# A change to a kernel

A Trainium2 kernel in raw Bass. Each change is traced through the code before it is run; then its result is given, and at the end why.

## The inputs

From the reference program:

~~~python
kernel_name = 'mk_decoder_preln_d2_seqx_r4_5f604c'
~~~

The reference program's inputs, by name, type and shape:

~~~text
x: float32 [8, 512, 256]
ctx_1024: float32 [8, 512, 256]
L0_attn_Wqkv: float32 [256, 768]
L0_attn_conv_w: float32 [256, 16, 4]
L0_attn_conv_b: float32 [256]
L0_attn_null_k: float32 [1, 1, 256]
L0_attn_null_v: float32 [1, 1, 256]
L0_attn_W_out: float32 [256, 256]
L0_attn_b_out: float32 [256]
L0_xattn_Wq: float32 [256, 256]
L0_xattn_bq: float32 [256]
L0_xattn_Wk: float32 [256, 256]
L0_xattn_bk: float32 [256]
L0_xattn_Wv: float32 [256, 256]
L0_xattn_bv: float32 [256]
L0_xattn_Wo: float32 [256, 256]
L0_xattn_bo: float32 [256]
L0_ffn_clip_x: float32 [1]
L0_ffn_clip_down: float32 [1]
L0_ffn_w_gate: float32 [704, 256]
L0_ffn_w_up: float32 [704, 256]
L0_ffn_w_down: float32 [256, 704]
L1_attn_Wq: float32 [256, 256]
L1_attn_Wk: float32 [256, 256]
L1_attn_Wv: float32 [256, 256]
L1_attn_Wo: float32 [256, 256]
L1_attn_lq1: float32 [16]
L1_attn_lk1: float32 [16]
L1_attn_lq2: float32 [16]
L1_attn_lk2: float32 [16]
L1_xattn_Wq: float32 [256, 256]
L1_xattn_Wk: float32 [256, 256]
L1_xattn_Wv: float32 [256, 256]
L1_ffn_w_gate: float32 [704, 256]
L1_ffn_w_up: float32 [704, 256]
L1_ffn_w_down: float32 [256, 704]
~~~

## The kernel

This version passes the check below. Parts that the changes do not touch are left out, as marked.

~~~python
from contextlib import ExitStack
import math
import numpy as np
import concourse.bass as bass
from concourse import mybir
ALU = mybir.AluOpType
ACT = mybir.ActivationFunctionType
AX = mybir.AxisListType
F32 = mybir.dt.float32
BF16 = mybir.dt.bfloat16
I32 = mybir.dt.int32
UPTO = 9
P = 128
B, S, D = 8, 512, 256
TT = S // P
HT = TT // 2
KT = D // P
# ... lines 18 to 29 left out
F = 704
FT = -(-F // P)
FR = [min(P, F - P * i) for i in range(FT)]
QMAX = 127.0
ROUND = 1.5 * 2 ** 23
def at(start, n):
    return bass.DynSlice(start, n)
# ... lines 37 to 41 left out
RING, PT_RING = 3, 6
# ... lines 43 to 50 left out
        self.sem, self.per = sem, per
    def at(self, turn, k):
        return turn * self.per + k
class Stage(ExitStack):
# ... lines 55 to 63 left out
    sem = nc.alloc_semaphore(name)
# ... lines 65 to 68 left out
def build(nc, ins, out, upto=99):
    with ExitStack() as ctx:
        x = ctx.enter_context(nc.sbuf_tensor("x", [P, NX, D], F32))
        mean_rstd = ctx.enter_context(nc.sbuf_tensor("mean_rstd", [P, NX, 2], F32))
        peak = ctx.enter_context(nc.sbuf_tensor("peak", [P, 2], F32))
        ident = ctx.enter_context(nc.sbuf_tensor("ident", [P, P], F32))
        ident16 = ctx.enter_context(nc.sbuf_tensor("ident16", [P, P], BF16))
        half = ctx.enter_context(nc.sbuf_tensor("half", [P, 32], F32))
        ones = ctx.enter_context(nc.sbuf_tensor("ones", [P, P], F32))
        banks = [ctx.enter_context(nc.psum_tensor(f"bank{i}", [P, 512], F32)) for i in range(8)]
        parts_dram = nc.dram_tensor("parts_dram", [B, 3, D, 2 * S], BF16, kind="Internal").ap()
# ... lines 80 to 88 stand in the diff
            g[name] = ctx.enter_context(nc.sbuf_tensor("f_" + name, [P, tiles, n], F32))
        if UPTO > 4:
            retention(nc, ins, g)
        if UPTO > 5:
# ... lines 93 to 95 left out
def store(nc, out, g):
    with ExitStack() as ctx:
        stored = ctx.enter_context(nc.semaphore("stored"))
        block = ctx.enter_context(nc.Block())
        @block.sync
        def _(sp):
            sp.dma_start(tiles_of(out), g["x"][:, :, :]).then_inc(stored, 16)
            sp.wait_ge(stored, 16)
def load_shared(nc, ctx, ins, g):
    ident, ident16, half, ones = g["ident"], g["ident16"], g["half"], g["ones"]
    with ExitStack() as c:
        ident_in = c.enter_context(nc.semaphore("ident_in"))
        block = c.enter_context(nc.Block())
        @block.sync
        def _(sp):
            sp.dma_start(ident[:, :], ins["ident"]).then_inc(ident_in, 16)
        @block.gpsimd
        def _(pool):
            pool.memset(half[:, :], -0.5)
            pool.memset(ones[:, :], 1.0)
        @block.vector
        def _(dve):
            dve.memset(g["peak"][:, :], 0.0)
            dve.wait_ge(ident_in, 16)
            dve.tensor_copy(ident16[:, :], ident[:, :])
def layer0_mixing(nc, ins, g):
    x, mean_rstd, peak = g["x"], g["mean_rstd"], g["peak"]
    ident, ident16, half, ones, pb, parts_dram = (g[k] for k in ("ident", "ident16", "half", "ones", "banks", "parts_dram"))
    with Stage(nc) as ctx:
        def sb(name, shape, dt=F32):
            return ctx.enter_context(nc.sbuf_tensor(name, shape, dt))
        def sem(name, per=1):
            return Tally(owned(nc, ctx, name), per)
# ... lines 129 to 167 left out
        odd = sb("odd", [P, KT, S // 2])
        z = sb("z", [P, HT, D])
        z_mid = sb("z_mid", [1, NCOS])
# ... lines 171 to 176 stand in the diff
        eps_done, eps2_done = sem("eps_done"), sem("eps2_done")
        rstd_done, rstd2_done = sem("rstd_done"), sem("rstd2_done")
        xh_done = sem("xh_done", 1)
# ... lines 180 to 228 left out
        def turns(eng, turn):
            turn(0, 0)
            turn(1, 1)
            with eng.Fori(0, (B - 4) // 2) as i:
# ... lines 233 to 247 left out
        block = ctx.enter_context(nc.Block())
        @block.sync
        def _(sp):
# ... lines 251 to 264 left out
            def turn(b, par, peeled=True):
                first, _, _, last = ends(b, peeled)
                if not last:
                    stack(b + 1, 1 - par)
                if not first:
                    sp.wait_ge(xa_done.sem, xa_done.at(b - 1, 2))
# ... lines 271 to 276 stand in the diff
        @block.gpsimd
        def _(pool):
            def root(b, n, aggr, eps_done, rstd_done):
                root_steps(pool, mv[:, n], var_eps[:, n], rstd[:, n], half, b, aggr, eps_done, rstd_done, pool_passed)
            def add_bias(b):
                xr = x[:, bass.ds(b * TT, TT), :]
                pool.tensor_tensor(xr, xr, bvo[:, :].unsqueeze(1).broadcast_to([P, TT, D]), ALU.add).then_inc(bias_added.sem, 1)
            def mask(b):
                for u in range(H0):
# ... lines 286 to 288 left out
                    pool.affine_select(out=p, in_=p, pattern=[[1, S]], compare_op=ALU.is_ge, fill=0.0, base=1,
                                       channel_multiplier=-CF).then_inc(masked.sem, 1)
            def turn(b, par, peeled=True):
                first, second, before_last, last = ends(b, peeled)
                if not (first or second):
                    root(b - 2, 1, aggr2, eps2_done, rstd2_done)
                if not (before_last or last):
# ... lines 296 to 301 stand in the diff
            for p in range(2):
                pool.wait_ge(set_up.sem, p + 3)
                pool.memset(ks[p][ROWS:ROWS + 2, :, :], 1.0).then_inc(set_up.sem, 1)
# ... lines 305 to 362 left out
            def turn(b, par, peeled=True):
                first, _, _, last = ends(b, peeled)
                copy_ntop(b)
                if not last:
                    columns(b + 1)
                    parts(b + 1)
                if not first:
                    copy_ot(b - 1)
                if not last:
                    copy_vt(b + 1)
                if not first:
                    copy_z(b - 1)
                exponentials(b)
# ... lines 376 to 383 left out
        def _(pe):
# ... lines 385 to 390 left out
            def project_qk(b, first=False):
# ... lines 392 to 399 left out
                for f in range(KT):
                    dst = pb[2][:, NK0 * f:NK0 * (f + 1)]
# ... lines 402 to 407 left out
            def project_v(b):
                for f in range(KT):
                    dst = pb[3][:, NK0 * f:NK0 * (f + 1)]
# ... lines 411 to 422 left out
            def row_chunk(b, par, n):
# ... lines 424 to 430 left out
                for i in range(heads_at[t]):
                    dst = pb[3 + n % 2][:, nk * i:nk * (i + 1)]
# ... lines 433 to 440 left out
            def scores(b, par, u):
                if u >= RING:
                    pe.wait_ge(pt_done.sem, pt_done.at(b, u - RING + 1))
                dst = pb[u % RING][:, :]
                pe.matmul(dst, ks[par][:, u, 0:P], qs[par][:, u, :], start=True, stop=True).then_inc(st_done.sem, 1)
# ... lines 446 to 561 left out
        def _(dve):
# ... lines 563 to 577 left out
            def parts(b):
                def third_part(n):
                    dve.wait_ge(part2.sem, part2.at(b, n + 1))
                    dve.tensor_tensor(part_of(2, n), rest_of(n), part_of(1, n), ALU.subtract).then_inc(part3.sem, 1)
                for n in range(3):
                    dve.wait_ge(part1.sem, part1.at(b, n + 1))
                    dve.tensor_tensor(rest_of(n), projected(n), part_of(0, n), ALU.subtract).then_inc(rest_done.sem, 1)
# ... lines 585 to 591 left out
            def maximum(b, n):
# ... lines 593 to 595 left out
                dve.tensor_reduce(top[:, t, h0:h0 + nh],
                                  pb[3 + n % 2][:, 0:nk * nh].rearrange("p (h k) -> p h k", h=nh),
                                  AX.X, ALU.max).then_inc(max_done.sem, 1)
            def minus_maxima(b):
                dve.wait_ge(max_done.sem, max_done.at(b, len(chunks)))
                dve.tensor_scalar(ntop[:, :, 0:H0], top[:, :, :], -1.0, None, ALU.mult).then_inc(hi_done.sem, 1)
                dve.wait_ge(hi_done.sem, hi_done.at(b, 1))
                dve.scalar_tensor_tensor(ntop[:, :, H0:2 * H0], top[:, :, :], -1.0, ntop[:, :, 0:H0],
                                         ALU.mult, ALU.subtract).then_inc(ntop_done.sem, 1)
            def divide(b, n):
                dve.wait_ge(nd_turned.sem, nd_turned.at(b, n + 1))
                dve.reciprocal(rden[:, n % 2, :], pb[7][:, :].rearrange("p (a c) -> p a c", c=32)[:, :, DH0]).then_inc(rden_done.sem, 1)
                dve.wait_ge(rden_done.sem, rden_done.at(b, n + 1))
                dve.tensor_tensor(o[:, :, 64 * n:64 * (n + 1)].rearrange("p t (h d) -> p t h d", h=4),
                                  pb[7][:, :].rearrange("p (t h c) -> p t h c", t=TT, h=4)[:, :, :, 0:DH0],
                                  rden[:, n % 2, :].rearrange("p (t h) -> p t h", t=TT).unsqueeze(3).broadcast_to([P, TT, 4, DH0]),
                                  ALU.mult).then_inc(o_done.sem, 1)
            def fold(b):
                dve.wait_ge(ot_done.sem, ot_done.at(b, KT))
                last = S // 2
                dve.tensor_tensor(even[:, :, 1:last], ot[:, :, 1:last], ot[:, :, S - 1:last:-1], ALU.add).then_inc(folded.sem, 1)
                dve.tensor_tensor(odd[:, :, 1:last], ot[:, :, 1:last], ot[:, :, S - 1:last:-1], ALU.subtract).then_inc(folded.sem, 1)
                dve.tensor_copy(even[:, :, 0:last + 1:last], ot[:, :, 0:last + 1:last]).then_inc(folded.sem, 1)
                dve.tensor_copy(odd[:, :, 0:1], ot[:, :, 0:1]).then_inc(folded.sem, 1)
            def add_transform(b):
                dve.wait_ge(bias_added.sem, bias_added.at(b, 1))
                for m in range(TT):
# ... lines 623 to 625 left out
                    dve.tensor_tensor(xr, xr, f[:, 0:NCOS], ALU.add).then_inc(fft_step.sem, 1)
                    xr = x[:, b * TT + m, NCOS:D]
                    dve.tensor_tensor(xr, xr, f[:, NSIN:0:-1], ALU.add).then_inc(fft_step.sem, 1)
                    dve.wait_ge(fft_step.sem, fft_step.at(b, 4 * m + 2))
                    xr = x[:, b * TT + m, 1:NCOS - 1]
                    dve.tensor_tensor(xr, xr, f[:, NCOS:D], ALU.subtract).then_inc(fft_step.sem, 1)
                    xr = x[:, b * TT + m, NCOS:D]
                    dve.tensor_tensor(xr, xr, f[:, D - 1:NCOS - 1:-1], ALU.add).then_inc(fft_step.sem, 1)
            def add_cross(b):
                dve.wait_ge(fft_step.sem, fft_step.at(b, 4 * TT))
                for n in range(2):
# ... lines 637 to 639 left out
                    dve.tensor_tensor(xr, xr, pb[3 + n][:, :].rearrange("p (t n) -> p t n", t=2), ALU.add).then_inc(xa_added.sem, 1)
            def next_moments(b):
                dve.wait_ge(xa_added.sem, xa_added.at(b, 2))
                moments(b, 1, bn2, aggr2)
                for t in range(TT):
                    dve.tensor_reduce(ext[:, t, 0:1], x[:, b * TT + t, :], AX.X, ALU.max)
                    last = dve.tensor_reduce(ext[:, t, 1:2], x[:, b * TT + t, :], AX.X, ALU.min)
                last.then_inc(ext_done.sem, 1)
            def next_peak(b):
# ... lines 649 to 651 left out
                for i in range(2):
                    last = dve.tensor_tensor(ext[:, :, i], ext[:, :, i], mv[:, 1, :, 0], ALU.subtract)
                last.then_inc(ext_done.sem, 1)
                dve.wait_ge(ext_done.sem, ext_done.at(b, 2))
                dve.scalar_tensor_tensor(ext2[:, :], ext[:, :, 1], -1.0, ext[:, :, 0], ALU.mult, ALU.max).then_inc(ext_done.sem, 1)
                dve.wait_ge(ext_done.sem, ext_done.at(b, 3))
                dve.tensor_tensor(ext2[:, :], ext2[:, :], rstd[:, 1, :], ALU.mult).then_inc(ext_done.sem, 1)
                dve.wait_ge(ext_done.sem, ext_done.at(b, 4))
                dve.tensor_reduce(ext[:, 0, 0:1], ext2[:, :], AX.X, ALU.max).then_inc(ext_done.sem, 1)
# ... lines 661 to 666 left out
            def turn(b, par, peeled=True):
# ... lines 668 to 687 left out
                for u in range(H0):
                    if u in turn_after:
                        divide(b, turn_after[u])
                    if not last:
                        for n in chunks_after[u]:
# ... lines 693 to 698 stand in the diff
            normalise(0)
            dve.wait_ge(x_in.sem, 16)
            moments(1, 0, bn, aggr)
# ... lines 702 to 707 stand in the diff
            turns(dve, turn)
# ... lines 709 to 714 stand in the diff
            next_moments(B - 1)
            next_peak(B - 1)
def setup_layer0(nc, ins, g, wq, wck, wcv, wf, bf, wvo, bvo, kv_bias, null_row, cos_t, sin_t, cos_mid, mask_qk, first_in, x_in, tables_in):
    ones, pb = g["ones"], g["banks"]
    with ExitStack() as ctx:
        def sb(name, shape, dt=F32):
            return ctx.enter_context(nc.sbuf_tensor(name, shape, dt))
        def sem(name):
            return ctx.enter_context(nc.semaphore(name))
# ... lines 724 to 739 left out
        block = ctx.enter_context(nc.Block())
        @block.sync
        def _(sp):
            sp.dma_start(wkv_t[:, :, :, :], ins["wkv_t"]).then_inc(conv_in, 16)
            sp.dma_start(taps[:, :, :, :], ins["taps"]).then_inc(conv_in, 16)
            for dst, name in ((wout_t, "wout_t"), (four, "four"), (wv, "l0x_wv"), (wo_t, "l0x_wo_t")):
                sp.dma_start(dst[:, :, :], ins[name]).then_inc(rest_in, 16)
# ... lines 747 to 786 left out
        def _(dve):
            for w in range(2):
                for i in range(CF):
                    dst = (wck, wcv)[w]
                    dve.wait_ge(conv_folded, w * CF + i + 1)
                    dve.tensor_copy(dst[:, i, :, :], pb[w * CF + i][:, :].rearrange("p (k n) -> p k n", k=KT)).then_inc(copied, 1)
            dve.wait_ge(rest_in, 16 * 8)
            dve.tensor_copy(mask_qk[:, :], m1[:, :])
            for n, dst in enumerate((wf, wvo)):
                dve.wait_ge(folded, n + 1)
                dve.tensor_copy(dst[:, :, :], pb[n][:, :].rearrange("p (k n) -> p k n", k=KT))
            for n, dst in enumerate((bf, bvo)):
                dve.wait_ge(folded, n + 3)
                dve.tensor_copy(dst[:, :], pb[2 + n][0:(1, P)[n], 0:D])
def quantised_ffn(nc, ins, g):
    x, mean_rstd, peak, ident16, ones, pb = (g[k] for k in ("x", "mean_rstd", "peak", "ident16", "ones", "banks"))
    with Stage(nc) as ctx:
        def sb(name, shape, dt=F32):
            return ctx.enter_context(nc.sbuf_tensor(name, shape, dt))
        def sem(name, per=1):
            return Tally(owned(nc, ctx, name), per)
        h = sb("h", [P, FT, B * S])
        wg = sb("wg", [P, KT, F], BF16)
        wu = sb("wu", [P, KT, F], BF16)
        wd = sb("wd", [P, FT, D], BF16)
        sw = sb("sw", [P, 2, FT])
        sd = sb("sd", [P, D])
        level = sb("level", [P, 2, 2])
        rq = sb("rq", [P, NX])
        setup_quantised(nc, ins, g, wg, wu, wd, sw, sd, level, rq)
        with ExitStack() as inner:
            ctx2 = inner
            def sb(name, shape, dt=F32):
                return ctx2.enter_context(nc.sbuf_tensor(name, shape, dt))
# ... lines 821 to 825 left out
            scaled = sem("scaled", 2)
# ... lines 827 to 829 left out
            gate_done = sem("gate_done", FT)
            up_done = sem("up_done", FT)
            silu_done = sem("silu_done", FT)
# ... lines 833 to 839 stand in the diff
                turn(0, first=True)
                with eng.Fori(1, B - 1) as b:
                    turn(b)
                turn(B - 1, last=True)
            @block.gpsimd
            def _(pool):
                def scale_x(b, first=False):
                    if not first:
                        pool.wait_ge(rounded.sem, rounded.at(b - 1, 2))
                    pool.sem_inc(pool_passed2.sem, 1)
                    pool.tensor_tensor(xs[:, :, :], x[:, at(b * TT, TT), :],
                                       mean_rstd[:, at(b * TT, TT), 0].unsqueeze(2).broadcast_to([P, TT, D]),
                                       ALU.subtract).then_inc(scaled.sem, 1)
                    pool.wait_ge(scaled.sem, scaled.at(b, 1))
                    pool.sem_inc(pool_passed2.sem, 1)
                    pool.tensor_tensor(xs[:, :, :], xs[:, :, :], rq[:, at(b * TT, TT)].unsqueeze(2).broadcast_to([P, TT, D]),
                                       ALU.mult).then_inc(scaled.sem, 1)
                def turn(b, first=False, last=False):
# ... lines 858 to 864 stand in the diff
                    dve.wait_ge(scaled.sem, scaled.at(b, 2))
                    dve.tensor_scalar(xs[:, :, :], xs[:, :, :], ROUND, ROUND + QMAX, ALU.add, ALU.min).then_inc(rounded.sem, 1)
                    dve.wait_ge(rounded.sem, rounded.at(b, 1))
                    dve.tensor_scalar(xq[:, :, :], xs[:, :, :], ROUND - QMAX - 1, ROUND, ALU.max, ALU.subtract).then_inc(rounded.sem, 1)
                def largest(b, i):
                    dve.tensor_reduce(hmax[0:FR[i], i:i + 1], h[0:FR[i], i, bass.ds(b * S, S)], AX.X, ALU.max,
                                      apply_absolute_value=True).then_inc(hmax_done.sem, 1)
                def turn(b, first=False, last=False):
                    for i in range(FT):
                        n = FR[i]
# ... lines 875 to 878 left out
                        dve.scalar_tensor_tensor(h[0:n, i, bass.ds(b * S, S)], pb[5 + 2 * (i % 2)][0:n, :], sw[0:n, 1, i:i + 1],
                                                 gate[0:n, i % 2, :], ALU.mult, ALU.mult).then_inc(h_done.sem, 1)
# ... lines 881 to 887 left out
                    dve.wait_ge(hmax_done.sem, hmax_done.at(b, FT))
                    dve.tensor_reduce(hmax[:, FT:FT + 1], hmax[:, 0:FT], AX.X, ALU.max).then_inc(hmax_done.sem, 1)
                    dve.wait_ge(hmax_done.sem, hmax_done.at(b, FT + 1))
# ... lines 891 to 898 stand in the diff
            def _(pe):
                def turn_x(b):
                    pe.wait_ge(rounded.sem, rounded.at(b, 2))
# ... lines 902 to 906 left out
                def turn(b, first=False, last=False):
                    pe.wait_ge(xqt_done.sem, xqt_done.at(b, 1))
                    for i in range(FT):
                        n = FR[i]
# ... lines 911 to 922 left out
                pipelined(pe, turn)
            @block.scalar
            def _(act):
# ... lines 926 to 929 left out
                def turn(b, first=False, last=False):
                    for i in range(FT):
                        n = FR[i]
                        act.wait_ge(gate_done.sem, gate_done.at(b, i + 1))
                        if i >= 2:
                            act.wait_ge(h_done.sem, h_done.at(b, i - 1))
                        elif not first:
                            act.wait_ge(h_done.sem, h_done.at(b - 1, FT - 1 + i))
                        act.activation(gate[0:n, i % 2, :], pb[4 + 2 * (i % 2)][0:n, :], ACT.Silu, scale=sw[0:n, 0, i:i + 1])\
                           .then_inc(silu_done.sem, 1)
                    if not last:
                        copy_xqt(b + 1)
                act.activation(gate[:, 0, 0:1], ones[:, 0:1], ACT.Silu)
                copy_xqt(0)
                pipelined(act, turn)
        level_of(nc, ins, g, level, 1)
        with ExitStack() as inner:
            ctx3 = inner
            def sb(name, shape, dt=F32):
                return ctx3.enter_context(nc.sbuf_tensor(name, shape, dt))
# ... lines 950 to 971 left out
            def _(act):
# ... lines 973 to 977 left out
                def turn(b, par, first=False, last=False):
                    if not last:
                        scale_h(b + 1, 1 - par, early=first)
                    act.wait_ge(hclip.sem, hclip.at(b, 1))
                    act.activation(hq[:, par, :, :], hr[:, par, :, :], ACT.Copy, bias=-ROUND).then_inc(hq_done.sem, 1)
# ... lines 983 to 985 left out
            def _(dve):
                def add(b, par):
                    for n in range(2):
                        dve.wait_ge(down_done.sem, down_done.at(b, n + 1))
                        dve.tensor_tensor(y[:, n, :, :], pb[2 * par + n][:, :].rearrange("p (t n) -> p t n", t=2),
                                          sdh[:, :].unsqueeze(1).broadcast_to([P, 2, D]), ALU.mult).then_inc(y_done.sem, 1)
# ... lines 992 to 994 left out
                        dve.tensor_tensor(xr, xr, y[:, n, :, :], ALU.add).then_inc(added.sem, 1)
                def turn(b, par, first=False, last=False):
                    dve.wait_ge(hscaled.sem, hscaled.at(b, 1))
                    dve.tensor_scalar(hr[:, par, :, :], hr[:, par, :, :], ROUND + QMAX, ROUND - QMAX - 1, ALU.min, ALU.max)\
                       .then_inc(hclip.sem, 1)
                    if not first:
                        add(b - 1, 1 - par)
                dve.tensor_scalar(sdh[:, :], sd[:, :], level[:, 1, 0:1], None, ALU.mult).then_inc(sdh_done.sem, 1)
# ... lines 1003 to 1006 left out
            def _(pe):
                def turn(b, par, first=False, last=False):
                    pe.wait_ge(hq_done.sem, hq_done.at(b, 1))
                    for t in range(TT):
                        for i in range(FT):
                            n = FR[i]
                            done = pe.matmul(pb[2 * par + t // 2][:, D * (t % 2):D * (t % 2 + 1)], hq[0:n, par, i, P * t:P * (t + 1)],
                                             wd[0:n, i, :], start=i == 0, stop=i == FT - 1)
                        if t % 2:
                            done.then_inc(down_done.sem, 1)
                turns(pe, turn)
def level_of(nc, ins, g, level, n):
    with ExitStack() as ctx:
        clip = ctx.enter_context(nc.sbuf_tensor(f"clip{n}", [P, 1], F32))
        w = ctx.enter_context(nc.sbuf_tensor(f"level_work{n}", [P, 5], F32))
# ... lines 1022 to 1025 left out
        block = ctx.enter_context(nc.Block())
        @block.sync
        def _(sp):
            sp.dma_start(clip[:, :], ins["clip"][n]).then_inc(clip_in, 16)
        @block.scalar
        def _(act):
            act.wait_ge(clip_in, 16)
            act.activation(w[:, 0:1], clip[:, :], ACT.Exp, scale=-1.0).then_inc(exp_done, 1)
        @block.gpsimd
        def _(pool):
            pool.partition_all_reduce(w[:, 1:2], g["peak"][:, n:n + 1], P, bass.bass_isa.ReduceOp.max).then_inc(peak_all, 1)
        @block.vector
        def _(dve):
            dve.wait_ge(exp_done, 1)
            dve.tensor_scalar(w[:, 2:3], w[:, 0:1], 1.0, None, ALU.add).then_inc(step, 1)
            dve.wait_ge(step, 1)
            dve.reciprocal(w[:, 3:4], w[:, 2:3]).then_inc(step, 1)
            dve.wait_ge(step, 2)
            dve.wait_ge(peak_all, 1)
            dve.tensor_tensor(w[:, 4:5], w[:, 3:4], w[:, 1:2], ALU.mult).then_inc(step, 1)
            dve.wait_ge(step, 3)
            dve.tensor_scalar(level[:, n, 0:1], w[:, 4:5], 1.0 / QMAX, None, ALU.mult).then_inc(step, 1)
            dve.wait_ge(step, 4)
            dve.reciprocal(level[:, n, 1:2], level[:, n, 0:1]).then_inc(step, 1)
            dve.wait_ge(step, 5)
def setup_quantised(nc, ins, g, wg, wu, wd, sw, sd, level, rq):
    ident, ident16, ones, pb, mean_rstd = (g[k] for k in ("ident", "ident16", "ones", "banks", "mean_rstd"))
    level_of(nc, ins, g, level, 0)
    with ExitStack() as ctx:
        def sb(name, shape, dt=F32):
# ... lines 1056 to 1116 stand in the diff
                for k in range(KT):
                    dve.tensor_copy(dst[:, k, :], pb[2 * n + k][:, 0:F // 2].bitcast(BF16))
            dve.wait_ge(w_turned, 3)
            dve.tensor_copy(wd[:, 0:4, :], pb[4][:, :].bitcast(BF16).rearrange("p (i n) -> p i n", i=4))
            dve.tensor_copy(wd[:, 4, :], pb[5][:, 0:D // 2].bitcast(BF16))
            dve.tensor_copy(wd[0:FR[-1], 5, :], pb[5][0:FR[-1], D // 2:D].bitcast(BF16))
            dve.wait_ge(sd_done, 1)
            dve.tensor_copy(sd[:, :], pb[6][:, 0:D])
# ... lines 1125 to 1138 stand in the diff
                    c = D * (i % 4) + P * k
                    last = pe.transpose(pb[4 + i // 4][0:m, c // 2:(c + P) // 2].bitcast(BF16),
                                        q[2][:, k, P * i:P * i + m], ident16[:, :])
            last.then_inc(w_turned, 1)
            pe.wait_ge(diag_done, KT)
            for k in range(KT):
                last = pe.matmul(pb[6][:, P * k:P * (k + 1)], ones[:, :], diag[:, k, :], start=True, stop=True)
# ... lines 1146 to 1154 left out
def normalise_steps(dve, x, mv, rstd, xh, b, rstd_done, xh_done):
    dve.wait_ge(rstd_done.sem, rstd_done.at(b, 1))
    for t in range(TT):
        last = dve.tensor_scalar(xh[:, t, :], x[:, b * TT + t, :], mv[:, t, 0:1], rstd[:, t:t + 1], ALU.subtract, ALU.mult)
    last.then_inc(xh_done.sem, 1)
def root_steps(pool, mv, var_eps, rstd, half, b, aggr, eps_done, rstd_done, passed):
    pool.wait_ge(aggr.sem, aggr.at(b, TT))
    pool.sem_inc(passed.sem, 1)
    pool.tensor_scalar(var_eps[:, :], mv[:, :, 1], EPS, None, ALU.add).then_inc(eps_done.sem, 1)
    pool.wait_ge(eps_done.sem, eps_done.at(b, 1))
    pool.tensor_tensor(rstd[:, :], var_eps[:, :], half[:, 0:TT], ALU.pow).then_inc(rstd_done.sem, 1)
def differential_attention(nc, ins, g):
    x, ident, ident16, half, pb, parts_dram = (g[k] for k in ("x", "ident", "ident16", "half", "banks", "parts_dram"))
    with Stage(nc) as ctx:
        def sb(name, shape, dt=F32):
            return ctx.enter_context(nc.sbuf_tensor(name, shape, dt))
        def sem(name, per=1):
            return Tally(owned(nc, ctx, "d_" + name), per)
# ... lines 1173 to 1235 left out
        block = ctx.enter_context(nc.Block())
# ... lines 1237 to 1251 left out
            def turn(b, par, first, last):
                if not last:
                    stack(b + 1, 1 - par)
                    maxima(b + 1, 1 - par)
# ... lines 1256 to 1259 left out
        def _(pool):
            def root(b):
                root_steps(pool, mv, var_eps, rstd, half, b, aggr, eps_done, rstd_done, pool_passed)
            def rms_eps(b):
                pool.wait_ge(ms_done.sem, ms_done.at(b, 1))
                pool.sem_inc(pool_passed.sem, 1)
                pool.tensor_scalar(ms[:, :], ms[:, :], 1.0 / DV1, EPS, ALU.mult, ALU.add).then_inc(ms_eps.sem, 1)
# ... lines 1267 to 1282 left out
            def turn(b, par, first, last, ahead=True):
                if not last and ahead:
                    root(b + 2)
                if not first:
                    rms_eps(b - 1)
                    for i in range(3):
                        rms_root(b - 1, i)
                mask(b, first)
# ... lines 1291 to 1355 left out
            def turn(b, par, first, last):
                copy_ntop(b)
                copy_v(b)
                if not last:
                    columns(b + 1)
                if not first:
                    square(b - 1)
                if not last:
                    parts(b + 1)
                exponentials(b, first, last)
# ... lines 1366 to 1372 left out
        def _(pe):
# ... lines 1374 to 1400 left out
            def row_chunk(b, par, n):
# ... lines 1402 to 1407 left out
                for i in range(heads_at[t]):
                    dst = pb[3 + n % 2][:, nk * i:nk * (i + 1)]
# ... lines 1410 to 1508 left out
        def _(dve):
# ... lines 1510 to 1513 left out
            def parts(b):
                def third_part(n):
                    dve.wait_ge(part2.sem, part2.at(b, n + 1))
                    dve.tensor_tensor(part_of(2, n), rest[:, n, :], part_of(1, n), ALU.subtract).then_inc(part3.sem, 1)
# ... lines 1518 to 1564 left out
            def add(b):
# ... lines 1566 to 1601 left out
def setup_differential(nc, ins, g, wq, wk, wv, wo, causal_qk, pick, neg_lam):
    with ExitStack() as ctx:
        def sb(name, shape, dt=F32):
            return ctx.enter_context(nc.sbuf_tensor(name, shape, dt))
# ... lines 1606 to 1610 left out
        w_in = ctx.enter_context(nc.semaphore("d_w_in"))
# ... lines 1612 to 1615 left out
        block = ctx.enter_context(nc.Block())
        @block.sync
        def _(sp):
            sp.dma_start(m[:, :], ins["causal"]).then_inc(m_in, 16)
            sp.dma_start(lqk[:, :, :], ins["lqk"]).then_inc(m_in, 16)
            for dst, name in ((wo, "d_wo"), (wq, "d_wq"), (wk, "d_wk"), (wv, "d_wv")):
                sp.dma_start(dst[:, :, :], ins[name]).then_inc(w_in, 16)
            sp.wait_ge(w_in, 64)
        @block.gpsimd
        def _(pool):
            pool.memset(pick[:, :, :], 0.0).then_inc(pick_set, 1)
            pool.wait_ge(pick_set, 1)
            for s in range(2):
                pool.memset(pick[:, s, s:s + 1], 1.0)
        @block.scalar
        def _(act):
            act.wait_ge(step, 2)
            act.activation(lam[:, :], dots[:, :], ACT.Exp).then_inc(lam_exp, 1)
        @block.vector
        def _(dve):
            dve.wait_ge(m_in, 32)
            dve.tensor_copy(causal_qk[:, :], m[:, :])
            dve.tensor_tensor(prod[:, :, :], lqk[:, 0:2, :], lqk[:, 2:4, :], ALU.mult).then_inc(step, 1)
            dve.wait_ge(step, 1)
            dve.tensor_reduce(dots[:, :], prod[:, :, :], AX.X, ALU.add).then_inc(step, 1)
            dve.wait_ge(lam_exp, 1)
            dve.scalar_tensor_tensor(neg_lam[:, :], lam[:, 1:2], LAMBDA_INIT, lam[:, 0:1], ALU.subtract, ALU.subtract)
            dve.wait_ge(w_in, 64)
            dve.tensor_scalar(wo[:, :, :], wo[:, :, :], 1.0 - LAMBDA_INIT, None, ALU.mult)
def retention(nc, ins, g):
    x, ident, half, pb, wg, wu, wd = (g[k] for k in ("x", "ident", "half", "banks", "wg", "wu", "wd"))
    with Stage(nc) as ctx:
        def sb(name, shape, dt=F32):
            return ctx.enter_context(nc.sbuf_tensor(name, shape, dt))
        def sem(name, per=1):
            return Tally(owned(nc, ctx, "r_" + name), per)
# ... lines 1652 to 1667 left out
        raw = [sb("f_raw_gate", [P, FT * D]), sb("f_raw_up", [P, FT * D]), sb("f_raw_down", [P, KT * F])]
# ... lines 1669 to 1672 left out
        raw_in, padded, w_step = sem("raw_in"), sem("padded"), sem("w_step")
# ... lines 1674 to 1683 left out
        block = ctx.enter_context(nc.Block())
        score_at = ((4, 0), (5, 0), (6, 0), (5, S - P))
        sum_at = ((7, 0), (7, D), (4, 0), (4, D))
        def pipelined(eng, turn, weight=None):
            for b in range(2):
                turn(b, first=b == 0)
                if weight:
                    weight(b)
            with eng.Fori(2, B - 2) as b:
                turn(b)
            turn(B - 2, before_last=True)
            if weight:
                weight(2)
            turn(B - 1, last=True)
# ... lines 1698 to 1700 left out
        def _(sp):
# ... lines 1702 to 1706 left out
            for n, name in enumerate(("l1f_gate", "l1f_up")):
                full = (FT - 1) * P
# ... lines 1709 to 1725 left out
            def turn(b, first=False, before_last=False, last=False):
                if not last:
                    rotate(b + 1)
                if not (before_last or last):
                    root(b + 2)
# ... lines 1731 to 1813 left out
            def turn(b, first=False, before_last=False, last=False):
                scores(b, first)
                if last:
                    turn_weight(0)
                if not last:
                    project_qk(b + 1)
                sums(b)
                if not last:
                    project_v(b + 1)
# ... lines 1823 to 1837 left out
        def _(dve):
# ... lines 1839 to 1858 left out
            def add(b):
# ... lines 1860 to 1865 left out
            def turn(b, first=False, before_last=False, last=False):
                decayed(b)
                if not last:
                    products(b + 1)
                add(b)
                if not (before_last or last):
                    norm(b + 2)
# ... lines 1873 to 1887 left out
    for src, amax, scale, inv, a, m, step, base in jobs:
        dve.tensor_reduce(amax, src, AX.X, ALU.max, apply_absolute_value=True).then_inc(step, 1)
    for src, amax, scale, inv, a, m, step, base in jobs:
        dve.wait_ge(step, base + 1)
        dve.tensor_scalar(scale, amax, 1.0 / 6.0, 1e-12, ALU.mult, ALU.max).then_inc(step, 1)
    for src, amax, scale, inv, a, m, step, base in jobs:
        dve.wait_ge(step, base + 2)
        dve.reciprocal(inv, scale).then_inc(step, 1)
    for src, amax, scale, inv, a, m, step, base in jobs:
# ... lines 1897 to 1899 left out
    for src, amax, scale, inv, a, m, step, base in jobs:
        dve.wait_ge(step, base + 4)
        dve.tensor_scalar(m.bitcast(I32), a.bitcast(I32), 0x7F800000, None, ALU.bitwise_and).then_inc(step, 1)
    for src, amax, scale, inv, a, m, step, base in jobs:
        dve.wait_ge(step, base + 5)
        dve.tensor_scalar(m, m, 1.0, 1.5 * 2 ** 22, ALU.max, ALU.mult).then_inc(step, 1)
    for src, amax, scale, inv, a, m, step, base in jobs:
# ... lines 1907 to 1913 left out
def fp4_ffn(nc, ins, out, g):
    x, ident, half, pb, wg, wu, wd = (g[k] for k in ("x", "ident", "half", "banks", "wg", "wu", "wd"))
    with Stage(nc) as ctx:
        def sb(name, shape, dt=F32):
            return ctx.enter_context(nc.sbuf_tensor(name, shape, dt))
        def sem(name, per=1):
            return Tally(owned(nc, ctx, "f_" + name), per)
# ... lines 1921 to 1949 left out
        block = ctx.enter_context(nc.Block())
        def pipelined(eng, turn):
            turn(0, first=True)
            turn(1, second=True)
            with eng.Fori(2, turns - 2) as i:
                turn(i)
            turn(turns - 2, before_last=True)
            turn(turns - 1, last=True)
# ... lines 1958 to 1960 left out
        def _(sp):
            with sp.Fori(0, turns) as i:
                sp.wait_ge(added.sem, added.at(i, PAIR))
                sp.dma_start(tiles_of(out)[:, bass.ds(i * PAIR, PAIR), :], x[:, bass.ds(i * PAIR, PAIR), :]).then_inc(stored.sem, 16)
            sp.wait_ge(stored.sem, 16 * turns)
# ... lines 1966 to 1979 left out
            def turn(i, first=False, second=False, before_last=False, last=False):
                if not (before_last or last):
                    root(i + 2)
                for n in range(PAIR):
                    pool.wait_ge(h_step[n].sem, h_step[n].at(i, 7))
                    if not first:
                        pool.wait_ge(hq_turned.sem, hq_turned.at(i - 1, n + 1))
                    fp4_back(pool, blocks(ha[:, n, :]), blocks(hm[:, n, :]), hs[:, n, 1, :], blocks(hq[:, n, :]),
                             h_step[n].sem, h_step[n].at(i, 7))
                if not (before_last or last):
                    quantised_x(i + 2)
# ... lines 1991 to 2004 left out
            def turn(i, first=False, second=False, before_last=False, last=False):
                for n in range(PAIR):
                    act.wait_ge(gate_done.sem, gate_done.at(i, n + 1))
                    for j in range(2):
                        silu = act.activation(gate[:, n, half_f * j:half_f * (j + 1)], pb[1 + j][:, 0:half_f], ACT.Silu)
                    silu.then_inc(silu_done.sem, 1)
                    if not first:
                        copy_hqt(i - 1, n)
                if not last:
                    copy_xqt(i + 1)
# ... lines 2015 to 2062 left out
            def turn(i, first=False, second=False, before_last=False, last=False):
                pe.wait_ge(xqt_done.sem, xqt_done.at(i, 1))
                for n in range(PAIR):
                    gate(i, n, first)
                    if not first:
                        turn_h(i - 1, n, second)
                    up(i, n)
                    if n and not last:
                        turn_x(i + 1)
                    if not first:
                        down(i - 1, n, second)
# ... lines 2074 to 2079 left out
        def _(dve):
# ... lines 2081 to 2113 left out
            def add(i, n):
# ... lines 2115 to 2141 left out
def arranged(inputs):
    a = {k: np.asarray(v) for k, v in inputs.items()}
    def rows(w):
# ... lines 2145 to 2163 left out
    base = (np.arange(0, D, 2, dtype=f) + f(0.4 * D)) / f(1.4 * D)
    scale = base[:, None] ** (pos[None, :] / f(512.0))
    freqs = f(1.0) / f(10000.0) ** (np.arange(half_dim, dtype=f) / f(half_dim))
    turn = pos[None, :] * freqs[:, None]
# ... lines 2168 to 2219 left out
~~~

## The check

Each version is built for the chip and then run in the instruction-level simulator with its race detector on. The run must end, and the outputs must be finite and agree with the reference within bounds. A version can fail by a data race, a semaphore race, a deadlock, NaN or inf, wrong values, a read of memory that it has not written, or a refusal by the build. The simulator fills memory that was never written with NaN and refuses most reads of bytes that still belong to an earlier tile.

## Change 1, to the kernel above

~~~diff
--- before.py
+++ after.py
@@ -80,9 +80,12 @@
         g = dict(x=x, mean_rstd=mean_rstd, peak=peak, ident=ident, ident16=ident16, half=half, ones=ones,
                  banks=banks, parts_dram=parts_dram)
         load_shared(nc, ctx, ins, g)
-        layer0_mixing(nc, ins, g)
-        if UPTO > 2:
-            quantised_ffn(nc, ins, g)
+        with ExitStack() as c:
+            g["q_weights"] = [c.enter_context(nc.sbuf_tensor(f"q_weight{n}", [P, FT * D if n < 2 else KT * F], BF16)) for n in range(3)]
+            g["w_scale"] = c.enter_context(nc.sbuf_tensor("w_scale", [P, 3, FT], F32))
+            layer0_mixing(nc, ins, g)
+            if UPTO > 2:
+                quantised_ffn(nc, ins, g)
         if UPTO > 3:
             differential_attention(nc, ins, g)
         for name, tiles, n in (("wg", KT, F), ("wu", KT, F), ("wd", FT, D)):
@@ -171,6 +174,10 @@
         ctx_t = sb("ctx_t", [P, KT, S])
         ext = sb("ext", [P, TT, 2])
         ext2 = sb("ext2", [P, TT])
+        q_weights, w_scale = g["q_weights"], g["w_scale"]
+        raw = [sb(f"raw_weight{n}", [P, FT * D if n < 2 else KT * F]) for n in range(3)]
+        w_inv = sb("w_inv", [P, 3, FT])
+        raw_in, raw_padded, w_step = sem("raw_in"), sem("raw_padded"), sem("w_step")
         ctx_in = sem("ctx_in", 16)
         bn, bn2 = sem("bn", TT), sem("bn2", TT)
         aggr, aggr2 = sem("aggr", TT), sem("aggr2", TT)
@@ -271,6 +278,13 @@
                 sp.dma_start(ctx_t[:, :, :], ins["ctx_t"][b]).then_inc(ctx_in.sem, 16)
                 if not last:
                     maxima(b + 1, 1 - par)
+            for n, name in enumerate(("l0f_gate", "l0f_up")):
+                full = (FT - 1) * P
+                sp.dma_start(raw[n][:, 0:(FT - 1) * D].rearrange("p (t n) -> p t n", t=FT - 1),
+                             ins[name][0:full, :].rearrange("(t p) n -> p t n", p=P)).then_inc(raw_in.sem, 16)
+                sp.dma_start(raw[n][0:FR[-1], (FT - 1) * D:FT * D], ins[name][full:F, :]).then_inc(raw_in.sem, 16)
+            sp.dma_start(raw[2][:, :].rearrange("p (t n) -> p t n", t=KT), ins["l0f_down"].rearrange("(t p) n -> p t n", p=P))\
+              .then_inc(raw_in.sem, 16)
             stack(0, 0)
             maxima(0, 0)
             turns(sp, turn)
@@ -296,6 +310,9 @@
                     root(b + 2, 0, aggr, eps_done, rstd_done)
                 mask(b)
                 add_bias(b)
+            for n in range(2):
+                pool.memset(raw[n][FR[-1]:P, (FT - 1) * D:FT * D], 1.0).then_inc(raw_padded.sem, 1)
+                pool.wait_ge(raw_padded.sem, n + 1)
             pool.memset(xt[:, :, 0:CF], 0.0).then_inc(set_up.sem, 1)
             pool.memset(v[:, :, :, DH0:2 * DH0], 1.0).then_inc(set_up.sem, 1)
             pool.memset(v_last[:, :, :, DH0:2 * DH0], 1.0).then_inc(set_up.sem, 1)
@@ -693,6 +710,25 @@
                             maximum(b + 1, n)
                 if not last:
                     minus_maxima(b + 1)
+            def quantise_weight(n):
+                rows = raw[n][:, :].rearrange("p (t n) -> p t n", t=FT if n < 2 else KT)
+                nt = rows.shape[1]
+                dve.wait_ge(raw_in.sem, 16 * 5)
+                dve.wait_ge(raw_padded.sem, 2)
+                base = sum(5 + t for t in (FT, FT, KT)[0:n])
+                dve.tensor_reduce(w_scale[:, n, 0:nt], rows, AX.X, ALU.max, apply_absolute_value=True).then_inc(w_step.sem, 1)
+                dve.wait_ge(w_step.sem, base + 1)
+                dve.reciprocal(w_inv[:, n, 0:nt], w_scale[:, n, 0:nt]).then_inc(w_step.sem, 1)
+                dve.wait_ge(w_step.sem, base + 2)
+                dve.tensor_scalar(w_inv[:, n, 0:nt], w_inv[:, n, 0:nt], QMAX, None, ALU.mult).then_inc(w_step.sem, 1)
+                dve.tensor_scalar(w_scale[:, n, 0:nt], w_scale[:, n, 0:nt], 1.0 / QMAX, None, ALU.mult).then_inc(w_step.sem, 1)
+                dve.wait_ge(w_step.sem, base + 4)
+                for t in range(nt):
+                    dve.tensor_scalar(rows[:, t, :], rows[:, t, :], w_inv[:, n, t:t + 1], ROUND, ALU.mult, ALU.add).then_inc(w_step.sem, 1)
+                dve.wait_ge(w_step.sem, base + 4 + nt)
+                dve.tensor_scalar(raw[n][:, :], raw[n][:, :], ROUND + QMAX, ROUND - QMAX - 1, ALU.min, ALU.max).then_inc(w_step.sem, 1)
+                dve.wait_ge(w_step.sem, base + 5 + nt)
+                dve.tensor_scalar(q_weights[n][:, :], raw[n][:, :], ROUND, None, ALU.subtract)
             dve.wait_ge(set_up.sem, 7)
             dve.wait_ge(first_in.sem, 16)
             moments(0, 0, bn, aggr)
@@ -702,6 +738,8 @@
             parts(0)
             copy_v(0, 0)
             normalise(1)
+            quantise_weight(0)
+            quantise_weight(1)
             for n in range(len(chunks)):
                 maximum(0, n)
             minus_maxima(0)
@@ -709,6 +747,7 @@
             next_moments(B - 2)
             divide(B - 1, 3)
             fold(B - 1)
+            quantise_weight(2)
             next_peak(B - 2)
             add_transform(B - 1)
             add_cross(B - 1)
@@ -833,7 +872,7 @@
             h_done = sem("h_done", FT)
             hmax_done = sem("hmax_done", FT + 1)
             peak_done = sem("peak_done", 1)
-            padded = sem("padded")
+            padded, h_padded = sem("padded"), sem("h_padded")
             dve_passed2, pool_passed2 = sem("dve_passed2"), sem("pool_passed2")
             block = ctx2.enter_context(nc.Block())
             def pipelined(eng, turn):
@@ -858,7 +897,13 @@
                     if not last:
                         scale_x(b + 1)
                 scale_x(0, first=True)
-                pipelined(pool, turn)
+                scale_x(1)
+                pool.wait_ge(scaled.sem, scaled.at(1, 2))
+                pool.memset(h[FR[-1]:P, FT - 1, :], 0.0).then_inc(h_padded.sem, 1)
+                pool.wait_ge(h_padded.sem, 1)
+                turn(1)
+                with pool.Fori(2, B - 1) as b:
+                    turn(b)
             @block.vector
             def _(dve):
                 def round_x(b):
@@ -891,8 +936,7 @@
                     dve.tensor_tensor(peak[:, 1:2], peak[:, 1:2], hmax[:, FT:FT + 1], ALU.max).then_inc(peak_done.sem, 1)
                     dve.wait_ge(peak_done.sem, peak_done.at(b, 1))
                 dve.memset(hmax[:, :], 0.0).then_inc(padded.sem, 1)
-                dve.memset(h[FR[-1]:P, FT - 1, :], 0.0).then_inc(padded.sem, 1)
-                dve.wait_ge(padded.sem, 2)
+                dve.wait_ge(padded.sem, 1)
                 round_x(0)
                 pipelined(dve, turn)
             @block.tensor
@@ -1056,61 +1100,18 @@
             return ctx.enter_context(nc.sbuf_tensor(name, shape, dt))
         def sem(name):
             return ctx.enter_context(nc.semaphore(name))
-        w = [sb("raw_gate", [P, FT, D]), sb("raw_up", [P, FT, D]), sb("raw_down", [P, KT, F])]
-        q = [sb("q_gate", [P, FT, D], BF16), sb("q_up", [P, FT, D], BF16), sb("q_down", [P, KT, F], BF16)]
-        amax = sb("w_amax", [P, 3, FT])
-        inv = sb("w_inv", [P, 3, FT])
-        dscale = sb("dscale", [P, KT])
+        q = [w[:, :].rearrange("p (t n) -> p t n", t=t) for w, t in zip(g["q_weights"], (FT, FT, KT))]
+        w_scale = g["w_scale"]
         diag = sb("diag", [P, KT, P])
-        w_in = sem("w_in")
-        w_pad = sem("w_pad")
-        wstep = sem("wstep")
-        w_ready = sem("w_ready")
         diag_done = sem("diag_done")
         w_turned = sem("w_turned")
         sd_done = sem("sd_done")
         block = ctx.enter_context(nc.Block())
-        @block.gpsimd
-        def _(pool):
-            for n in range(2):
-                pool.memset(w[n][FR[-1]:P, FT - 1, :], 1.0).then_inc(w_pad, 1)
-                pool.wait_ge(w_pad, n + 1)
-        @block.sync
-        def _(sp):
-            for n, name in enumerate(("l0f_gate", "l0f_up")):
-                full = (FT - 1) * P
-                sp.dma_start(w[n][:, 0:FT - 1, :], ins[name][0:full, :].rearrange("(t p) n -> p t n", p=P)).then_inc(w_in, 16)
-                sp.dma_start(w[n][0:FR[-1], FT - 1, :], ins[name][full:F, :]).then_inc(w_in, 16)
-            sp.dma_start(w[2][:, :, :], ins["l0f_down"].rearrange("(t p) n -> p t n", p=P)).then_inc(w_in, 16)
         @block.vector
         def _(dve):
-            done = 0
-            dve.wait_ge(w_in, 16 * 5)
-            dve.wait_ge(w_pad, 2)
-            for n in range(3):
-                nt = w[n].shape[1]
-                dve.tensor_reduce(amax[:, n, 0:nt], w[n][:, :, :], AX.X, ALU.max, apply_absolute_value=True).then_inc(wstep, 1)
-                done += 1
-                dve.wait_ge(wstep, done)
-                dve.reciprocal(inv[:, n, 0:nt], amax[:, n, 0:nt]).then_inc(wstep, 1)
-                dst = sw[:, n, :] if n < 2 else dscale[:, :]
-                dve.tensor_scalar(dst, amax[:, n, 0:nt], 1.0 / QMAX, None, ALU.mult).then_inc(wstep, 1)
-                done += 2
-                dve.wait_ge(wstep, done)
-                dve.tensor_scalar(inv[:, n, 0:nt], inv[:, n, 0:nt], QMAX, None, ALU.mult).then_inc(wstep, 1)
-                done += 1
-                dve.wait_ge(wstep, done)
-                for t in range(nt):
-                    dve.tensor_scalar(w[n][:, t, :], w[n][:, t, :], inv[:, n, t:t + 1], ROUND, ALU.mult, ALU.add).then_inc(wstep, 1)
-                done += nt
-                dve.wait_ge(wstep, done)
-                dve.tensor_scalar(w[n][:, :, :], w[n][:, :, :], ROUND + QMAX, ROUND - QMAX - 1, ALU.min, ALU.max).then_inc(wstep, 1)
-                done += 1
-                dve.wait_ge(wstep, done)
-                dve.tensor_scalar(q[n][:, :, :], w[n][:, :, :], ROUND, None, ALU.subtract).then_inc(w_ready, 1)
             for k in range(KT):
-                dve.tensor_scalar(diag[:, k, :], ident[:, :], dscale[:, k:k + 1], None, ALU.mult).then_inc(diag_done, 1)
-            dve.tensor_scalar(sw[:, :, :], sw[:, :, :], level[:, 0, 0:1], None, ALU.mult)
+                dve.tensor_scalar(diag[:, k, :], ident[:, :], w_scale[:, 2, k:k + 1], None, ALU.mult).then_inc(diag_done, 1)
+            dve.tensor_scalar(sw[:, :, :], w_scale[:, 0:2, :], level[:, 0, 0:1], None, ALU.mult)
             dve.tensor_scalar(rq[:, :], mean_rstd[:, :, 1], level[:, 0, 1:2], None, ALU.mult)
             for n, dst in enumerate((wg, wu)):
                 dve.wait_ge(w_turned, n + 1)
@@ -1125,14 +1126,12 @@
         @block.tensor
         def _(pe):
             for n in range(2):
-                pe.wait_ge(w_ready, n + 1)
                 for k in range(KT):
                     for i in range(FT):
                         m = FR[i]
                         last = pe.transpose(pb[2 * n + k][:, P * i // 2:(P * i + m) // 2].bitcast(BF16),
                                             q[n][0:m, i, P * k:P * (k + 1)], ident16[0:m, 0:m])
                 last.then_inc(w_turned, 1)
-            pe.wait_ge(w_ready, 3)
             for i in range(FT):
                 m = FR[i]
                 for k in range(KT):
~~~

### Trace

1. Hunks in order.
 - `build`: allocates `q_weight0..2` (BF16) and `w_scale` around the first two stages.
 - `layer0_mixing`: adds `raw_weight0..2`, `w_inv` and the semaphores `raw_in`, `raw_padded`, `w_step`.
 - sync: five weight loads before `stack(0, 0)`.
 - gpsimd: two pad memsets with `raw_padded`.
 - vector: `quantise_weight(n)`, called for 0 and 1 after `normalise(1)`, and for 2 after `fold(B - 1)`.
 - `quantised_ffn`: the memset of `h` rows 64 to 127 moves to gpsimd with `h_padded`; the pool pipeline is unrolled; `padded` drops to 1.
 - `setup_quantised`: loads, quantising and the `w_ready` waits go; `q` becomes views, and `w_scale` replaces `amax` and `dscale`.

2. Shapes. F = 704 gives FT = 6 and FR[-1] = 64; KT = 2. Each of `raw[0]` and `raw[1]` has 1536 floats and `raw[2]` has 1408. `q_weights` match in length. The views `p (t n) -> p t n` give [128, 6, 256] twice and [128, 2, 704], which are the removed `q` shapes.

3. Is every byte of `raw` written before `quantise_weight` reads it? The first load writes columns 0 to 1279 on 128 partitions. The second writes `raw[n][0:64, 1280:1536]`. The pool memset writes `[64:128, 1280:1536]`. For `raw[2]`, 256 rows are exactly two blocks of 128, with 704 columns each. The loads make 5 increments of 16, and the wait is `16 * 5` = 80. The Trainium skill's DMA page warns that partial counts on a shared semaphore prove nothing; 80 is the full total of all five, so every engine has landed. `raw_padded` reaches 2 and 2 is waited for. In columns 1280 to 1535, DMA and memset touch disjoint partitions.

4. Can the new waits block startup? The five loads are issued without waits ahead of `stack(0, 0)`. The pool memsets come first in their sequence and wait only on their own increments: `raw_padded` 1, then 2. Vector waits for 80 and 2 before `maximum(0, n)`, and neither count depends on a later vector instruction. `set_up` receives no new increment, so `p + 3` and 7 keep their meaning.

5. Counts of `w_step`. In one call: reduce 1, reciprocal 2, two scalings 3 and 4, nt row steps, one clip, giving 5 + nt. The final subtraction has no increment.
 - n = 0: base 0, waits at 1, 2, 4, 10, 11.
 - n = 1: base 11, waits at 12, 13, 15, 21, 22.
 - n = 2: base 22, waits at 23, 24, 26, 28, 29; the total is 29.
Each base equals the earlier total. Every increment comes from vector, and each wait needs all increments issued so far.

6. Does `w_scale` get overwritten by `1.0 / QMAX` before the reciprocal has read it? The wait for `base + 2` comes between them, so the reciprocal is complete. The `w_inv` scaling follows that same wait, and its use as a pointer scalar follows `base + 4`. The skill's VectorE page warns that a same-engine read of a fresh `[P,1]` value is stale without a semaphore; here the semaphore is present. The clip waits for all row steps, and the subtraction waits for the clip.

7. Neighbours of the three calls. `normalise(1)` and `maximum(0, 0)` use `xh`, `x`, `top` and banks, none of which the calls touch. Around call 2, `next_peak` uses `ext`, `mv` and `rstd`. The final subtraction writes `q_weights` in the layer 0 block; its readers sit in a later block, past the `level_of` block. Earlier setup blocks likewise end in vector copies without increments whose results later blocks use, so the block boundary carries the order. Arithmetic matches the old: maximum, reciprocal times 127, maximum over 127.

8. `setup_quantised` without its removed waits. `wstep`, `w_ready`, `w_in` and `w_pad` guarded only `w`, `amax`, `inv`, `q`, `sw` and `dscale`. `diag` now reads `w_scale[:, 2, k:k + 1]`, k = 0 and 1, which n = 2 wrote. `sw` reads `w_scale[:, 0:2, :]`, all six columns of n = 0 and 1. Columns 2 to 5 of row 2 stay unwritten and unread. The transposes for n = 0 write banks 0 and 1, those for n = 1 banks 2 and 3, and down uses 4 and 5; vector reads each group only after `w_turned` 1, 2 or 3. Bank 6 follows `diag_done`, still KT increments.

9. Does the unrolled pool sequence drop or repeat a turn? Before: `scale_x(0)`, turn 0 = `scale_x(1)`, turns 1 to 6 = `scale_x(2)` to `scale_x(7)`, and turn 7 does nothing. After: `scale_x(0)`, `scale_x(1)`, `turn(1)` = `scale_x(2)`, and `Fori(2, 7)` gives `scale_x(3)` to `scale_x(7)`. Increments of `scaled` and `pool_passed2` stay 2 per turn. `scaled.at(1, 2)` is 1 * 2 + 2 = 4, exactly the count after `scale_x(1)`.

10. Does moving the `h` padding to gpsimd race with vector, which writes `h` in the same block? Vector writes `h[0:n, i, ...]`; at i = 5, n = 64, so partitions 0 to 63. `largest` reads `h[0:FR[i], ...]`, again 0 to 63. Pool writes 64 to 127. The second half that scales `h` is a later block after `level_of`, and pool has waited for `h_padded` 1. `hmax` is still memset, with `padded` now 1 matching one increment. The memset only delays `scale_x(2)`; that needs `rounded` 4, which vector supplies from `scaled` 4 without the memset.

11. Space. In the FFN the two added groups cost 8960 + 72 bytes. Printed persistent data are about 34.4 KB global and 108.2 KB in the stage, so about 152 KB with the new group. The second half shows `hr` 24576, `hq` 12288, `y` 4096 and `sdh` 1024, about 194 KB of roughly 213 KB usable, with some allocations left out. Layer 0 grows by 17920 + 72 + 9032 = 27024 bytes before padding, and most of its allocations are left out, so its total cannot be formed. The old tensor `w_inv` is removed, so that name does not clash.

12. Weighing. No printed line leads to a fault. The riskiest new access is the vector read of `raw` filled by sync and pool, closed by `dve.wait_ge(raw_in.sem, 16 * 5)` with `dve.wait_ge(raw_padded.sem, 2)`; next is the pool write of `h`, closed by the partition split at 64. The remaining exposure is the unseen SBUF total of layer 0, which would be a build refusal. The forecast is a pass.

Verdict before the run: it passes the check (chance of passing: 82 in 100).

### Result

The version passed the check.

## Why change 1 passed

A near version failed with a data race:

~~~text
RaceCondition: Serialization hazard (Pool instruction with Q7 core 0 writing SBUF partitions 64-79 then Pool instruction with Q7 core 4 writing SBUF partitions 64-79): the earlier instruction is Pool instruction #192 and engine Pool is only synchronized with Pool instructions through #191 when the current instruction issues; two Q7 cores both reading, or both writing, the same 16 SBUF partitions at the same time can corrupt data and hang the Pool engine (seen on trn2 hardware). Make the Pool engine wait for the earlier instruction's completion before it issues the current one.
Earlier instruction:
[cut]
~~~

From that version to this one:

~~~diff
--- before.py
+++ after.py
@@ -873,5 +873,5 @@
             hmax_done = sem("hmax_done", FT + 1)
             peak_done = sem("peak_done", 1)
-            padded = sem("padded")
+            padded, h_padded = sem("padded"), sem("h_padded")
             dve_passed2, pool_passed2 = sem("dve_passed2"), sem("pool_passed2")
             block = ctx2.enter_context(nc.Block())
@@ -900,5 +900,6 @@
                 scale_x(1)
                 pool.wait_ge(scaled.sem, scaled.at(1, 2))
-                pool.memset(h[FR[-1]:P, FT - 1, :], 0.0)
+                pool.memset(h[FR[-1]:P, FT - 1, :], 0.0).then_inc(h_padded.sem, 1)
+                pool.wait_ge(h_padded.sem, 1)
                 turn(1)
                 with pool.Fori(2, B - 1) as b:
~~~

The easiest place to break is the `h` padding, which this change moves from vector to gpsimd. `pool.memset(h[FR[-1]:P, FT - 1, :], 0.0)` starts at partition 64. Pool cores are counted from the operand's start partition, so core 0 writes 64-79.

The next Pool compute instruction is in `turn(1)`: `scale_x(2)` writes `xs[:, :, :]` from partition 0, where core 4 writes 64-79. The buffers differ, but the message's rule concerns two Q7 cores both writing the same 16 partitions at once. The wait on `rounded` in `scale_x(2)` covers the earlier `xs` work and says nothing of the memset.

The near version had no increment on the memset and no wait after it. Its message names core 0, then core 4, on "SBUF partitions 64-79", with Pool synchronized only through #191 and the earlier instruction being #192. The operands are cut, so the pair is likely this memset and the first subtract of `scale_x(2)`. Only `.then_inc(h_padded.sem, 1)`, `pool.wait_ge(h_padded.sem, 1)` and the semaphore's declaration differ, and they close it. On the other side, `pool.wait_ge(scaled.sem, scaled.at(1, 2))` completes the preceding multiply.

The `raw` pads also start at 64. `pool.wait_ge(raw_padded.sem, n + 1)` follows each, before the `xt` memset. No printed run removes that wait.

On a chip. No chip run of this version is shown, and a pass in the simulator leaves that open.

The trace in hindsight. The forecast was right, but the decisive risk was not examined. Step 10 came nearest: it noted that "pool has waited for `h_padded` 1", yet used this only for later readers of `h` and tested only Pool against vector. Step 4 likewise saw the `raw_padded` waits only as a deadlock question. Step 12 ranked the `raw` read as riskiest.

Step 11: "The second half shows `hr` 24576, `hq` 12288, `y` 4096 and `sdh` 1024" overstates what is printed: those declarations are left out, and the sizes were inferred from uses. The sum itself is 151696 + 41984 = 193680 bytes. The `w_step` counts 11, 22 and 29 and the layer 0 growth of 27024 bytes recount correctly. The pass settles the open layer 0 space doubt for the build.

To carry over. When a partial-partition memset moves onto Pool, compare its start partition with those of the Pool instructions on either side, even for different buffers. Where differently numbered cores write the same 16 partitions, look for a wait on the earlier instruction's completion.
